# A change to a kernel

A Trainium2 kernel in raw Bass. Each change is traced through the code before it is run; then its result is given, and at the end why.

## The inputs

From the reference program:

~~~python
kernel_name = 'mk_adaln_attn_ffn_d2_seqx_r8_2f8465'
~~~

The reference program's inputs, by name, type and shape:

~~~text
x: float32 [16, 128, 128]
itok_B_0_7: int32 [16]
fside_Bx2_0: float32 [16, 2]
condB_angle: float32 [16]
condB_zX: float32 [16]
condB_zY: float32 [16]
condB_zR: float32 [16]
itok_B_0_2: int32 [16]
L0_cond_weight: float32 [8, 128, 128]
L0_cond_bias: float32 [8, 128]
L0_attn_W_key: float32 [16, 128, 64]
L0_attn_W_query: float32 [16, 128, 64]
L0_attn_W_values: float32 [16, 128, 64]
L0_attn_W_output: float32 [16, 64, 128]
L0_attn_Bias_key: float32 [16, 64]
L0_attn_Bias_query: float32 [16, 64]
L0_attn_Bias_values: float32 [16, 64]
L0_attn_Bias_output: float32 [128]
L0_ffn_Wqkv: float32 [6, 128, 3072]
L0_ffn_q_scale: float32 [6, 64]
L0_ffn_k_scale: float32 [6, 64]
L0_ffn_Wo: float32 [6, 1024, 128]
L0_ffn_ln_g: float32 [6, 128]
L0_ffn_ln_b: float32 [6, 128]
L0_ffn_W1: float32 [6, 128, 682]
L0_ffn_b1: float32 [6, 682]
L0_ffn_W2: float32 [6, 341, 128]
L0_ffn_b2: float32 [6, 128]
L1_attn_Wq: float32 [128, 128]
L1_attn_Wk: float32 [128, 128]
L1_attn_Wv: float32 [128, 256]
L1_attn_Wg: float32 [128, 256]
L1_attn_Wgk1: float32 [128, 16]
L1_attn_Wgk2: float32 [16, 128]
L1_attn_bgk2: float32 [128]
L1_attn_Wo: float32 [256, 128]
L1_attn_rms_w: float32 [64]
L1_cond2_expert_wi: float32 [4, 128, 512]
L1_cond2_expert_wo: float32 [4, 512, 128]
L1_cond2_share_wi: float32 [3, 128, 512]
L1_cond2_share_wo: float32 [3, 512, 128]
L1_cond2_gate_vecs: float32 [3, 4]
L1_cond2_gate_w1: float32 [512, 128]
L1_cond2_gate_w2: float32 [128, 4]
L1_ffn_Wg: float32 [128, 8]
L1_ffn_bg: float32 [8]
L1_ffn_W1: float32 [8, 128, 128]
L1_ffn_b1: float32 [8, 128]
L1_ffn_W2: float32 [8, 128, 128]
L1_ffn_b2: float32 [8, 128]
~~~

## The kernel

This version passes the check below. Parts that the changes do not touch are left out, as marked.

~~~python
from contextlib import ExitStack
import numpy as np
import concourse.bass as bass
from concourse import mybir
F32 = mybir.dt.float32
BF16 = mybir.dt.bfloat16
I32 = mybir.dt.int32
ALU = mybir.AluOpType
ACT = mybir.ActivationFunctionType
AX = mybir.AxisListType
B = 16
P = 128
N = B * P
HALF = P // 2
CH = 4
CW = CH * P
NCH = B // CH
HEADS, HD = 16, 64
# ... lines 19 to 23 left out
DEPTH = 6
LOCAL = DEPTH * TICKS
WINDOW = 32
INNER = int(P * 4 * 2 / 3)
FCH = [(0, P), (P, P), (2 * P, INNER - 2 * P)]
SUBJ = 8
# ... lines 30 to 33 left out
SIDE, WIN = 16, 32
TILES = P // SIDE
QUADS = P // WIN
RG_STEPS = TILES // 2
# ... lines 38 to 48 left out
PI_BELOW = 3.1415925
GLH, GLK, GLV, RANK = 4, 32, 64, 16
# ... lines 51 to 58 stand in the diff
FFN_FIRST, FFN_EVERY = TICKS // NCH + L_PROJ, TICKS // NCH
F_SHIFT, F_MEAN, F_SQUARE, F_VAR, F_SPREAD, F_GATE, F_GELU, F_UP, F_DOWN = 0, 1, 2, 3, 5, 6, 10, 11, 14
SLOTS = LOCAL + L_PROJ + FFN_EVERY + 2
LOAD_UP, LOAD_DOWN = 17, 20
SLOT_V = ((0, 1), (0, 0), (1, 1))
BAND = 2 * WINDOW
# ... lines 65 to 85 left out
class Semaphores:
    def __init__(self, sem):
# ... lines 88 to 96 left out
        self.consts_set = sem("consts_set")
# ... lines 98 to 106 left out
        self.out_ready = sem("out_ready")
        self.out_stored = sem("out_stored")
        self.out_turned = sem("out_turned")
# ... lines 110 to 132 left out
        self.rg_consts = sem("rg_consts")
# ... lines 134 to 162 left out
        self.g_added = sem("g_added")
        self.g_steps = sem("g_steps")
# ... lines 165 to 173 left out
        self.g_rms = sem("g_rms")
        self.g_sg = sem("g_sg")
# ... lines 176 to 196 stand in the diff
        self.m_hot = sem("m_hot")
        self.m_up = sem("m_up")
        self.m_masked = sem("m_masked")
        self.m_y = sem("m_y")
# ... lines 201 to 203 left out
        self.m_gelu = sem("m_gelu")
        self.m_added = sem("m_added")
# ... lines 206 to 234 left out
        self.added = sem("attn_added")
def build(nc, d, out):
    with ExitStack() as ctx:
        def sb(name, shape, dt=F32):
            return ctx.enter_context(nc.sbuf_tensor(name, shape, dt))
        def sem(name):
            return ctx.enter_context(nc.semaphore(name))
        bank = [ctx.enter_context(nc.psum_tensor(f"bank{i}", [P, 512], F32)) for i in range(6)]
        scores = ctx.enter_context(nc.psum_tensor("scores", [P, 2, 512], F32))
        qk_ps = bank[0:2]
# ... lines 245 to 253 left out
        XT = sb("XT", [P, N])
        ZT = sb("ZT", [P, N])
        ident = sb("ident", [P, P])
# ... lines 257 to 262 left out
        ones = sb("ones", [P, P])
# ... lines 264 to 281 left out
        sq = [sb(f"sq{i}", [P, 512]) for i in range(2)]
# ... lines 283 to 286 left out
        qn = [qn_pair[:, i, :] for i in range(2)]
# ... lines 288 to 290 left out
        t2 = [t2_pair[:, i, :] for i in range(2)]
        qr_pair = sb("qr_pair", [P, 2, 512])
        qr = [qr_pair[:, i, :] for i in range(2)]
        qkT = [sb(f"qkT{i}", [P, 512]) for i in range(2)]
# ... lines 295 to 301 left out
        on = [sb(f"on{i}", [P, GV]) for i in range(2)]
# ... lines 303 to 308 left out
        step = sb("step", [P, 3, B])
# ... lines 310 to 325 left out
        xf = [sb(f"xf{i}", [P, CW]) for i in range(2)]
# ... lines 327 to 333 left out
        mask_wide, pick_wide = t1[0][:, 0:BAND], oT[1][0:ME, 0:ME * P]
# ... lines 335 to 352 left out
        e_up_w = sb("e_up_w", [P, 4 * F])
        e_spare = rg_win[:, :, :, :].rearrange("p b g w -> p (b g w)")
        e_down_w, e_sel = e_spare[:, 0:4 * F], (e_spare[:, 4 * F:8 * F], e_spare[:, 8 * F:12 * F])
# ... lines 356 to 362 left out
        rg_line = e_up_w[:, 0:4 * B * TILES]
        rg_centre = e_up_w[:, 512:512 + 2 * B * RG_GROUPS].rearrange("p (i n) -> p i n", i=2)
# ... lines 365 to 388 stand in the diff
            return e_down_w[:, e * F:(e + 1) * F].rearrange("p (j e) -> p j e", j=FJ) if e < 4 \
                else share_down[:, e - 4, :, :]
# ... lines 391 to 395 left out
        def over(ap, shape, axis):
            return ap.unsqueeze(axis).to_broadcast(shape)
# ... lines 398 to 400 left out
        def _(sp):
# ... lines 402 to 455 left out
            def load_up(up):
                sp.dma_start(w1[:, :], up).then_inc(s.wffn_loaded, 16)
            def load_down(dn):
                sp.dma_start(w2[:, 0:2, :], dn[0:2 * P, :].rearrange("(j p) e -> p j e", p=P))\
# ... lines 460 to 466 stand in the diff
            sp.wait_ge(s.rg_params, 64)
            for b in range(B):
                sp.wait_ge(a.added, b + 1)
# ... lines 470 to 487 left out
            sp.dma_start(share_down[:, :, :, :],
                         d["L1_cond2_share_wo"].rearrange("e (j p) f -> p e j f", p=P)).then_inc(s.e_loaded, 16)
            sp.dma_start(gw1[:, :, :], d["L1_cond2_gate_w1"].rearrange("(k p) f -> p k f", p=P))\
                .then_inc(s.e_loaded, 16)
            sp.dma_start(gw2[:, :], d["L1_cond2_gate_w2"]).then_inc(s.e_loaded, 16)
            sp.dma_start(typew[:, :], d["L1_cond2_gate_vecs"].rearrange("t e -> (t e)").partition_broadcast(P))\
# ... lines 494 to 500 stand in the diff
            for t in range(LOCAL + 32):
# ... lines 502 to 534 left out
                if l and l < DEPTH and t % TICKS == LOAD_DOWN:
                    sp.wait_ge(s.lf_y, l * NCH)
                    load_down(d["L0_ffn_W2"][l])
            sp.wait_ge(a.y_ready, B + LOCAL)
            sp.dma_start(m_w1[:, :].rearrange("p (e i) -> p e i", e=ME), d["L1_ffn_W1"].rearrange("e p i -> p e i"))\
# ... lines 540 to 549 stand in the diff
        def ends(kind, u):
# ... lines 551 to 935 left out
        def ffn_step(u):
            c, step = divmod(u - FFN_FIRST, FFN_EVERY)
            return (c, step) if 0 <= c < DEPTH * NCH else (None, None)
        def ffn_last(u):
            c, step = divmod(u - FFN_FIRST - F_DOWN - 2, FFN_EVERY)
# ... lines 941 to 946 stand in the diff
                pe.wait_ge(a.pT_moved, TICKS + t)
                pe.wait_ge(a.v_moved, TICKS + min(u - 1 - L_V, LOCAL - 1) + 1)
                for r in range(2):
                    mm = pe.transpose(pTl_ps[:, r * P:(r + 1) * P], pr[t % 2][:, r * P:(r + 1) * P], ident[:, :])
# ... lines 951 to 1057 left out
            def down(c, j):
                l, w = c // NCH, FCH[j][1]
                if j == 0:
                    pe.wait_ge(s.lf_gated, 3 * c + 3)
                    pe.wait_ge(s.wffn_loaded, l * 48 + 48)
                mm = pe.matmul(ffn_ps[:, :], w2[0:w, j, :], hg[j][0:w, :], start=(j == 0), stop=(j == 2))
                if j == 2:
                    mm.then_inc(s.lf_y, 1)
# ... lines 1066 to 1087 left out
        def dve_local(dve):
            def tables(l):
# ... lines 1090 to 1094 left out
                for f in range(2):
                    mine, other = slice(f * HD // 2, (f + 1) * HD // 2), slice((1 - f) * HD // 2, (2 - f) * HD // 2)
# ... lines 1097 to 1137 left out
            def state(c):
                l, at = c // NCH, slice(c % NCH * CW, (c % NCH + 1) * CW)
# ... lines 1140 to 1146 stand in the diff
                if live(t) and bursts(u - 1):
                    dve.wait_ge(a.v_ready, TICKS + t + 1)
# ... lines 1149 to 1168 left out
                if live(t) and t % GROUPS == GROUPS - 1:
                    b = t // GROUPS
                    dve.wait_ge(a.y_ready, B + t + 1)
                    at = slice(b % B * P, (b % B + 1) * P)
# ... lines 1173 to 1204 left out
                if live(t):
# ... lines 1206 to 1208 left out
                    dve.tensor_reduce(ss[t % 2][:, :, 0], heads(sq[t % 2][:, :]), AX.X, ALU.add).then_inc(a.summed, 1)
                    if t >= 2:
                        dve.wait_ge(a.rs_ready, t - 1)
                    dve.wait_ge(a.summed, t + 1)
# ... lines 1213 to 1218 stand in the diff
                    if live(u - L_PROB):
                        dve.wait_ge(a.o_ready, TICKS + u - L_PROB + 1)
                    dve.wait_ge(a.exp_ready, TICKS + t - 1)
                    dve.tensor_reduce(negmax[t % 2][:, :].rearrange("p (r a) -> p r a", r=2),
                                      sl_ps.rearrange("p r (a k) -> p r a k", a=2), AX.X, ALU.max, negate=True)\
                        .then_inc(a.negmax_ready, 1)
        def act_local(act):
# ... lines 1226 to 1245 left out
            for u in range(SLOTS):
# ... lines 1247 to 1252 left out
                if live(t):
# ... lines 1254 to 1256 left out
                    for h in range(GH):
                        ex = act.activation(pr[t % 2][:, h * BAND:(h + 1) * BAND],
                                            sl_ps[:, h // 2, h % 2 * BAND:(h % 2 + 1) * BAND],
                                            ACT.Exp, bias=negmax[t % 2][:, h:h + 1],
                                            scale=1.0, accum_out=sums[t % 2][:, h:h + 1])
# ... lines 1262 to 1277 left out
                if live(t) and not bursts(u - 1):
                    act.wait_ge(a.pT_ready, TICKS + t + 1)
                    act.wait_ge(a.o_ready, TICKS + t - 1)
                    act.copy(pT[t % 2][:, 0:GB], pTl_ps).then_inc(a.pT_moved, 1)
                t = u - L_TURN
                if live(t) and not bursts(u):
# ... lines 1284 to 1289 stand in the diff
                        act.wait_ge(s.lf_state, (b - B) // CH + 1)
                    if b >= 2:
                        act.wait_ge(a.v_ready, TICKS + u - GROUPS)
                    shift(xs[b % 2], ZT[:, b % B * P:(b % B + 1) * P], s.xs_ready)
# ... lines 1294 to 1332 left out
        def gla_pe(pe, c):
            at = bass.ds(c * CW, CW)
# ... lines 1335 to 1392 left out
            def ordered(ins):
                step_no[0] += 1
                ins.then_inc(s.g_steps, 1)
                dve.wait_ge(s.g_steps, c * GLA_STEPS + step_no[0])
# ... lines 1397 to 1439 left out
            def masked(j):
                k = c * CH + j
                dve.wait_ge(s.g_a, k + 1)
                if j >= 2:
                    dve.wait_ge(s.g_o, k - 1)
                dve.tensor_tensor(ga[j % 2][:, :].rearrange("p (h c t) -> p h c t", h=GLH, c=2),
                                  scores[:, j % 2, :].rearrange("p (c h t) -> p h c t", h=GLH, c=2),
                                  over(gmask[:, :].rearrange("p (c t) -> p c t", c=2), [P, GLH, 2, HALF], 1),
                                  ALU.mult).then_inc(s.g_masked, 1)
# ... lines 1449 to 1471 left out
        def gla_act(act, c):
# ... lines 1473 to 1482 left out
            act.activation(seqs_of(ge[:, :])[:, :, 0:HALF], seqs_of(gn[:, :])[:, :, 0:HALF], ACT.Exp,
                           scale=1.0 / GATE_NORM).then_inc(s.g_exp, 1)
# ... lines 1485 to 1511 left out
        def gla_pool(pool, c):
            for j in range(CH):
# ... lines 1514 to 1705 stand in the diff
                              ALU.is_equal).then_inc(s.m_equal, 1)
            dve.wait_ge(s.m_equal, c + 1)
            ordered(dve.tensor_tensor(by_seq(m_logits[:, :]), by_seq(m_logits[:, :]), over(m_rank[:, :], [P, CH, ME], 1),
# ... lines 1709 to 1732 stand in the diff
            pe.wait_ge(s.const_loaded, 16 * 7)
            for c in range(NCH):
# ... lines 1735 to 1754 left out
            pe.wait_ge(s.rg_consts, 9)
            pe_local(pe)
            pe.wait_ge(s.lf_state, DEPTH * NCH)
            pe.wait_ge(s.x_final, NCH)
# ... lines 1759 to 1779 stand in the diff
            dve.memset(ones[:, :], 1.0).then_inc(s.rg_consts, 1)
            dve.memset(mean_w[:, :], 1.0 / P).then_inc(s.rg_consts, 1)
            dve.memset(xs[0][HALF:P, 0:1], 0.0).then_inc(s.rg_consts, 1)
            dve.memset(xs[1][HALF:P, 0:1], 0.0).then_inc(s.rg_consts, 1)
            for i in range(2):
                dve.memset(xf[i][HALF:P, :].rearrange("p (b t) -> p b t", b=CH)[:, :, 0:1], 0.0)\
                    .then_inc(s.rg_consts, 1)
            rigid_phase(dve)
# ... lines 1788 to 1794 stand in the diff
            for c in range(2):
                dve.wait_ge(s.cond_turned, c + 1)
                dve.tensor_copy(condT[:, 4 * c:4 * c + 4, 0:P], scores[:, c, :].rearrange("p (s o) -> p s o", s=4))\
# ... lines 1798 to 1810 left out
            for c in range(NCH):
                at = slice(c * CW, (c + 1) * CW)
                dve.wait_ge(s.lf_state, (DEPTH - 1) * NCH + c + 1)
                dve.tensor_tensor(XT[:, at], XT[:, at], ZT[:, at], ALU.add).then_inc(s.x_final, 1)
            dve.wait_ge(s.x_final, NCH)
# ... lines 1816 to 1836 stand in the diff
            act.dma_start(offset[:, :, :], d["fside_Bx2_0"].partition_broadcast(P)).then_inc(s.rg_params, 16)
# ... lines 1838 to 1843 left out
            act_local(act)
# ... lines 1845 to 1870 stand in the diff
    half = np.arange(0, HD, 2, dtype=np.float64)
    freqs = tok[:, None] / 10000.0 ** (half / HD)[None, :]
    scale = ((half + 0.4 * HD) / (1.4 * HD))[None, :] ** ((tok - P // 2) / (WINDOW // 2))[:, None]
    two = lambda t: np.concatenate([t, t], 1)
    qk = np.stack([8.0 * two(scale), 1.0 / two(scale)], 1)
# ... lines 1876 to 1920 left out
~~~

## The check

Each version is built for the chip and then run in the instruction-level simulator with its race detector on. The run must end, and the outputs must be finite and agree with the reference within bounds. A version can fail by a data race, a semaphore race, a deadlock, NaN or inf, wrong values, a read of memory that it has not written, or a refusal by the build. The simulator fills memory that was never written with NaN and refuses most reads of bytes that still belong to an earlier tile. The race detector takes semaphore waits and drains, with what follows from them, as order. Queue order serves between TensorE's matmuls and transposes, except in the row-tile case below; on another engine it does not order a compute instruction's write after an earlier compute instruction's read, whatever the distance. It also counts as data races, when nothing orders them, two engines on one PSUM bank and 32-partition quadrant, reads included; two matmuls from different row tiles of one tiling mode into one bank and quadrant; and two Pool instructions in which different Q7 cores both read or both write the same 16 partitions, the cores being counted from each operand's start partition. A wait on an engine's compute instruction covers its earlier compute instructions. Most reads of SBUF or PSUM bytes last written under another tensor's name are refused, padding included.

## Change 1, to the kernel above

~~~diff
--- before.py
+++ after.py
@@ -51,8 +51,9 @@
 GATE_NORM = 16.0
 GLA_STEPS = 6 + 3 + 1 + 2 * CH
 TYPES, F, FJ, NEXP = 3, 512, 4, 7
-E_FREE, E_DOWN = 2, 10
+PAIRS, JOBS, MJOBS = B // 2, 5 * B, NCH * 8
 ME = 8
+M_FIRST = 60
 D_PREP, D_QKV, D_NORM, D_ROPE, D_TURN = 1, 2, 3, 4, 5
 D_V, D_SCORE, D_EXP, D_REC, D_PROB, D_OUT, D_PROJ = 6, 6, 7, 8, 9, 10, 11
 L_QKV, L_ROPE, L_TURN, L_SCORE, L_V, L_EXP, L_PROB, L_PROJ = 1, 2, 3, 4, 4, 5, 6, 7
@@ -176,21 +177,20 @@
         self.g_v_moved = sem("g_v_moved")
         self.x_final = sem("x_final")
         self.e_loaded = sem("e_loaded")
-        self.e_first = sem("e_first")
         self.e_gate_made = sem("e_gate_made")
         self.e_gate_read = sem("e_gate_read")
         self.e_steps = sem("e_steps")
+        self.e_mixed = sem("e_mixed")
         self.e_arg = sem("e_arg")
         self.e_exp = sem("e_exp")
-        self.e_scales = sem("e_scales")
+        self.e_typed = sem("e_typed")
+        self.m_zeroed = sem("m_zeroed")
         self.e_chosen = sem("e_chosen")
         self.e_up = sem("e_up")
         self.e_relu = sem("e_relu")
         self.e_moved = sem("e_moved")
         self.e_down = sem("e_down")
-        self.e_scaled = sem("e_scaled")
         self.m_loaded = sem("m_loaded")
-        self.m_copied = sem("m_copied")
         self.m_logit = sem("m_logit")
         self.m_onehot = sem("m_onehot")
         self.m_turned = sem("m_turned")
@@ -365,24 +365,22 @@
         rg_near = e_up_w[:, 1024:1024 + 2 * B * RG_GROUPS].rearrange("p (i n) -> p i n", i=2)
         rg_spot = e_up_w[:, 1536:1536 + B * RG_GROUPS]
         gw1, gw2 = l0_biases[:, 3 * F:].rearrange("p (k f) -> p k f", k=4), sb("gw2", [P, 4])
-        first = sb("first", [P, B])
-        gate_h = xf[0][:, 0:NEXP * FJ * B]
-        gate_in, gate_hid = sb("gate_in", [P, 4 * B]), sb("gate_hid", [P, B])
-        gate_p, gate_max, gate_diag = sb("gate_p", [B, 4]), sb("gate_max", [B, 1]), sb("gate_diag", [B, 4 * B])
+        gate_in, gate_hid = sb("gate_in", [P, 4, 2]), sb("gate_hid", [P, 2])
+        gate_p, gate_max = sb("gate_p", [P, 2, 4]), sb("gate_max", [P, 2])
         typew, typem = sb("typew", [P, TYPES * 4]), sb("typem", [P, TYPES])
         typei, etype = sb("typei", [P, B], I32), sb("etype", [1, B], I32)
         typef, is_type = sb("typef", [P, B]), sb("is_type", [P, B, TYPES])
-        pick, expw = sb("pick", [P, 4 * B]), sb("expw", [P, 4 * B])
-        scale5 = sb("scale5", [P, B, 5])
-        e_scale = [sb(f"e_scale{i}", [P, 5]) for i in range(2)]
+        pick = sb("pick", [P, TYPES * B])
+        type_scale = sb("type_scale", [P, B, 2])
         e_h = t1
         m_w1, m_w2 = wv, wo[:, :, :].rearrange("p c e -> p (c e)")
-        m_pick = sb("m_pick", [ME, ME * P], BF16)
-        m_b2 = sb("m_b2", [ME, P])
-        m_hotT, m_hot16 = qkT[0][0:ME, :], sb("m_hot16", [ME, CW], BF16)
+        m_pick = sb("m_pick", [P, ME * P], BF16)
+        m_b2 = sb("m_b2", [P, P])
+        m_hotT = qkT[0]
+        m_hot16 = [sb("m_hot16", [P, CW], BF16)[:, :], e_spare[:, 12 * F:12 * F + CW // 2].bitcast(BF16)]
         m_gate, m_gate_b, m_rank = sb("m_gate", [P, ME]), sb("m_gate_b", [P, ME]), sb("m_rank", [P, ME])
         m_logits, m_hot, m_max = sb("m_logits", [P, CH * ME]), sb("m_hot", [P, CH * ME]), sb("m_max", [P, CH])
-        m_src, m_g, m_h = sq[0], t2, qn
+        m_g, m_h = t2, qn
         def up_of(e):
             return e_up_w[:, e * F:(e + 1) * F] if e < 4 else share_up[:, (e - 4) * F:(e - 3) * F]
         def down_of(e):
@@ -460,7 +458,7 @@
                     .then_inc(s.wffn_loaded, 16)
                 sp.dma_start(w2[0:FCH[2][1], 2, :], dn[2 * P:INNER, :]).then_inc(s.wffn_loaded, 16)
             load_up(d["L0_ffn_W1"][0])
-            sp.wait_ge(s.consts_set, 4)
+            sp.wait_ge(s.consts_set, 7)
             sp.wait_ge(s.rg_params, 48)
             sp.dma_start(rg_images.rearrange("(p r n) -> p r n", p=P, r=5), over(rg_zero, [P, 5, RG_SIZE // P // 5], 1))\
                 .then_inc(s.rg_params, 16)
@@ -494,7 +492,7 @@
                 .then_inc(s.e_loaded, 16)
             sp.dma_start(typei[:, :], d["itok_B_0_2"].partition_broadcast(P)).then_inc(s.e_loaded, 16)
             sp.dma_start(etype[:, :], d["itok_B_0_2"].unsqueeze(0)).then_inc(s.e_loaded, 16)
-            sp.dma_start(m_b2[:, :], d["L1_ffn_b2"]).then_inc(s.m_loaded, 16)
+            sp.dma_start(m_b2[0:ME, :], d["L1_ffn_b2"]).then_inc(s.m_loaded, 16)
             sp.dma_start(m_gate[:, :], d["L1_ffn_Wg"]).then_inc(s.m_loaded, 16)
             sp.dma_start(m_gate_b[:, :], d["L1_ffn_bg"].partition_broadcast(P)).then_inc(s.m_loaded, 16)
             sp.dma_start(m_rank[:, :], d["c_rank"]).then_inc(s.m_loaded, 16)
@@ -540,10 +538,11 @@
                 .then_inc(s.m_loaded, 16)
             sp.dma_start(m_w2.rearrange("p (e i) -> p e i", e=ME), d["L1_ffn_W2"].rearrange("e p i -> p e i"))\
                 .then_inc(s.m_loaded, 16)
-            sp.wait_ge(s.out_ready, 4)
-            sp.dma_start(out.rearrange("b t f -> t b f"), ZT[:, :].rearrange("p (b f) -> p b f", b=B))\
-                .then_inc(s.out_stored, 16)
-            sp.wait_ge(s.out_stored, 16)
+            for c in range(NCH):
+                sp.wait_ge(s.out_ready, c + 1)
+                sp.dma_start(out[CH * c:CH * (c + 1)].rearrange("b t f -> t b f"),
+                             ZT[:, c * CW:(c + 1) * CW].rearrange("p (b f) -> p b f", b=CH)).then_inc(s.out_stored, 16)
+            sp.wait_ge(s.out_stored, 16 * NCH)
         def starts(kind, u):
             t = u - D_PREP
             return t // GROUPS if runs(kind, u, D_PREP) and t % GROUPS == 0 else None
@@ -941,6 +940,31 @@
             return c if step == 0 and 0 <= c < DEPTH * NCH else None
         def bursts(u):
             return ffn_step(u)[1] == F_GELU
+        def types_dve(dve):
+            step_no = [0]
+            def ordered(ins):
+                step_no[0] += 1
+                ins.then_inc(s.e_steps, 1)
+                dve.wait_ge(s.e_steps, step_no[0])
+            dve.wait_ge(s.e_loaded, 16 * 9)
+            tw = typew[:, :].rearrange("p (t e) -> p t e", t=TYPES)
+            ordered(dve.tensor_reduce(typem[:, :], tw, AX.X, ALU.max))
+            ordered(dve.tensor_tensor(tw, tw, over(typem[:, :], [P, TYPES, 4], 2), ALU.subtract))
+            ordered(dve.tensor_scalar(typew[:, :], typew[:, :], 10.0, None, ALU.mult))
+            dve.sem_inc(s.e_arg, 1)
+            ordered(dve.tensor_copy(typef[:, :], typei[:, :]))
+            for t in range(TYPES):
+                ordered(dve.tensor_scalar(is_type[:, :, t], typef[:, :], float(t), None, ALU.is_equal))
+            dve.wait_ge(s.e_exp, 1)
+            ordered(dve.tensor_reduce(typem[:, :], tw, AX.X, ALU.add))
+            ordered(dve.reciprocal(typem[:, :], typem[:, :]))
+            ordered(dve.tensor_tensor(tw, tw, over(typem[:, :], [P, TYPES, 4], 2), ALU.mult))
+            by_type = pick[:, :].rearrange("p (b t) -> p b t", b=B)
+            for i in range(2):
+                ordered(dve.tensor_tensor(by_type, is_type[:, :, :], over(typew[:, i:i + 11:5], [P, B, TYPES], 1),
+                                          ALU.mult))
+                dve.tensor_reduce(type_scale[:, :, i], by_type, AX.X, ALU.add).then_inc(s.e_typed, 1)
+                dve.wait_ge(s.e_typed, i + 1)
         def pe_local(pe):
             def turn_probs(t, u):
                 pe.wait_ge(a.p_scaled, TICKS + t + 1)
@@ -1140,7 +1164,6 @@
                 dve.wait_ge(s.lf_y, c + 1)
                 dve.scalar_tensor_tensor(ZT[:, at], ffn_ps[:, :], cols[:, R_B2 + l:R_B2 + l + 1], ZT[:, at],
                                          ALU.add, ALU.add).then_inc(s.lf_state, 1)
-            dve.wait_ge(s.consts_set, 4)
             tables(0)
             for u in range(SLOTS):
                 t = u - L_EXP
@@ -1213,6 +1236,8 @@
                     dve.tensor_reduce(ssc[t % 2][:, :], ss[t % 2][:, :, :], AX.X, ALU.max).then_inc(a.clamped, 1)
                 if u % TICKS == TICKS // 2 and u // TICKS + 1 < DEPTH:
                     tables(u // TICKS + 1)
+                if u == LOCAL + L_PROJ + 2:
+                    types_dve(dve)
                 t = u - L_SCORE
                 if live(t):
                     dve.wait_ge(a.sc_ready, TICKS + t + 1)
@@ -1284,6 +1309,9 @@
                     act.wait_ge(a.qkT_ready, TICKS + t + 1)
                     act.wait_ge(a.sc_ready, TICKS + t - 1)
                     act.copy(qkT[t % 2][:, :], turn_ps[:, :]).then_inc(a.qkT_moved, 1)
+                if u == LOCAL + L_PROJ + 2:
+                    act.wait_ge(s.e_arg, 1)
+                    act.activation(typew[:, :], typew[:, :], ACT.Exp).then_inc(s.e_exp, 1)
                 if live(u) and u % GROUPS == 0:
                     b = u // GROUPS
                     if b >= B:
@@ -1514,192 +1542,224 @@
                 k = c * CH + j
                 pool.wait_ge(s.g_mean, k + 1)
                 pool.tensor_tensor(grs[j % 2][:, :], gss[j % 2][:, :], neg_half[:, 0:GLH], ALU.pow).then_inc(s.g_rms, 1)
-        def gate_pe(pe):
+        def gate_at(n):
+            i, step = divmod(n - 10, 10)
+            return (i, step) if n >= 10 else (None, None)
+        def experts_pe(pe):
+            hid_ps, logit_ps = scores[:, 1, 0:2], scores[:, 1, 8:16]
+            def up(n):
+                b, x = divmod(n, 5)
+                if x == 0:
+                    pe.wait_ge(s.e_chosen, 2 * b + 2)
+                if n >= 2:
+                    pe.wait_ge(s.e_relu, n - 1)
+                w = e_sel[b % 2][:, x * F:(x + 1) * F] if x < 2 else up_of(2 + x)
+                for j in range(FJ):
+                    mm = pe.matmul(bank[n % 2][:, j * P:(j + 1) * P], w[:, j * P:(j + 1) * P], XT[:, b * P:(b + 1) * P],
+                                   start=True, stop=True)
+                mm.then_inc(s.e_up, 1)
+            def down(n):
+                b, x = divmod(n, 5)
+                pe.wait_ge(s.e_relu, n + 1)
+                if x == 0 and b >= 4:
+                    pe.wait_ge(s.e_moved, b - 3)
+                w = e_sel[b % 2][:, (2 + x) * F:(3 + x) * F].rearrange("p (j e) -> p j e", j=FJ) if x < 2 \
+                    else down_of(2 + x)
+                part = max(x - 1, 0) * P
+                for j in range(FJ):
+                    mm = pe.matmul(bank[2 + b % 4][:, part:part + P], w[:, j, :], e_h[n % 2][:, j * P:(j + 1) * P],
+                                   start=(x != 1 and j == 0), stop=(x != 0 and j == FJ - 1))
+                mm.then_inc(s.e_down, 1)
+            def hidden(i):
+                pe.wait_ge(s.e_gate_read, 4 * i + 2)
+                for k in range(4):
+                    mm = pe.matmul(hid_ps, gw1[:, k, :], gate_in[:, k, :], start=(k == 0), stop=(k == 3))
+                mm.then_inc(s.e_gate_made, 1)
+            def logits(i):
+                pe.wait_ge(s.e_gate_read, 4 * i + 3)
+                for u in range(2):
+                    mm = pe.matmul(logit_ps[:, 4 * u:4 * u + 4], gate_hid[:, u:u + 1].to_broadcast([P, P]), gw2[:, :],
+                                   start=True, stop=True)
+                mm.then_inc(s.e_gate_made, 1)
             pe.wait_ge(s.e_loaded, 16 * 9)
-            pe.wait_ge(s.e_first, 1)
-            for e in range(NEXP):
-                for j in range(FJ):
-                    at = (e * FJ + j) * B
-                    mm = pe.matmul(bank[0][:, at:at + B], up_of(e)[:, j * P:(j + 1) * P], first[:, :],
-                                   start=True, stop=True)
-            mm.then_inc(s.e_gate_made, 1)
-            pe.wait_ge(s.e_gate_read, 1)
-            for e in range(NEXP):
-                for j in range(FJ):
-                    at = (e * FJ + j) * B
-                    mm = pe.matmul(bank[1][:, e * B:(e + 1) * B], down_of(e)[:, j, :], gate_h[:, at:at + B],
-                                   start=(j == 0), stop=(j == FJ - 1))
-            mm.then_inc(s.e_gate_made, 1)
-            pe.wait_ge(s.e_gate_read, 3)
-            for k in range(4):
-                mm = pe.matmul(bank[2][:, 0:B], gw1[:, k, :], gate_in[:, k * B:(k + 1) * B], start=(k == 0),
-                               stop=(k == 3))
-            mm.then_inc(s.e_gate_made, 1)
-            pe.wait_ge(s.e_gate_read, 4)
-            pe.matmul(bank[3][0:B, 0:4], gate_hid[:, :], gw2[:, :], start=True, stop=True).then_inc(s.e_gate_made, 1)
-            pe.wait_ge(s.e_gate_read, 5)
-            pe.matmul(bank[4][:, 0:4 * B], ones[0:B, :], gate_diag[:, :], start=True, stop=True)\
-                .then_inc(s.e_gate_made, 1)
-        def gate_dve(dve):
+            up(0)
+            for n in range(JOBS):
+                if n + 1 < JOBS:
+                    up(n + 1)
+                down(n)
+                i, step = gate_at(n)
+                if step == 2:
+                    hidden(i)
+                if step == 4:
+                    logits(i)
+                if n == M_FIRST:
+                    moe_logits(pe, 0)
+                if n == M_FIRST + 4:
+                    moe_turn(pe, 0)
+            pe.wait_ge(s.m_loaded, 16 * 6)
+            hidden(PAIRS - 1)
+            moe_up(pe, 0)
+            logits(PAIRS - 1)
+        def relu_dve(dve, n):
+            b, x = divmod(n, 5)
+            dve.wait_ge(s.e_up, n + 1)
+            dve.wait_ge(s.e_relu, n)
+            if n >= 2:
+                dve.wait_ge(s.e_down, n - 1)
+            if x < 2:
+                dve.tensor_scalar(e_h[n % 2][:, :], bank[n % 2][:, :], type_scale[:, b, x:x + 1], 0.0, ALU.mult, ALU.max)\
+                    .then_inc(s.e_relu, 1)
+            else:
+                dve.tensor_scalar(e_h[n % 2][:, :], bank[n % 2][:, :], 0.0, None, ALU.max).then_inc(s.e_relu, 1)
+        def experts_dve(dve):
             step_no = [0]
             def ordered(ins):
                 step_no[0] += 1
-                ins.then_inc(s.e_steps, 1)
-                dve.wait_ge(s.e_steps, step_no[0])
-            dve.wait_ge(s.g_added, NCH)
-            dve.tensor_copy(first[:, :].unsqueeze(2), XT[:, :].rearrange("p (b t) -> p b t", b=B)[:, :, 0:1])\
-                .then_inc(s.e_first, 1)
-            dve.wait_ge(s.e_loaded, 16 * 9)
-            tw = typew[:, :].rearrange("p (t e) -> p t e", t=TYPES)
-            ordered(dve.tensor_reduce(typem[:, :], tw, AX.X, ALU.max))
-            ordered(dve.tensor_tensor(tw, tw, over(typem[:, :], [P, TYPES, 4], 2), ALU.subtract))
-            ordered(dve.tensor_scalar(typew[:, :], typew[:, :], 10.0, None, ALU.mult))
-            dve.sem_inc(s.e_arg, 1)
-            dve.wait_ge(s.e_exp, 1)
-            ordered(dve.tensor_reduce(typem[:, :], tw, AX.X, ALU.add))
-            ordered(dve.reciprocal(typem[:, :], typem[:, :]))
-            ordered(dve.tensor_tensor(tw, tw, over(typem[:, :], [P, TYPES, 4], 2), ALU.mult))
-            ordered(dve.tensor_copy(typef[:, :], typei[:, :]))
-            for t in range(TYPES):
-                ins = dve.tensor_scalar(is_type[:, :, t], typef[:, :], float(t), None, ALU.is_equal)
-                ordered(ins)
-            for i in range(2):
-                ordered(dve.tensor_tensor(pick[:, 0:B * TYPES].rearrange("p (b t) -> p b t", b=B), is_type[:, :, :],
-                                          over(typew[:, i:i + 11:5], [P, B, TYPES], 1), ALU.mult))
-                ordered(dve.tensor_reduce(scale5[:, :, i], pick[:, 0:B * TYPES].rearrange("p (b t) -> p b t", b=B),
-                                          AX.X, ALU.add))
-            ordered(dve.memset(expw[:, :], 0.0))
-            ew = expw[:, :].rearrange("p (e b) -> p e b", e=4)
-            for t in range(TYPES):
-                for i in range(2):
-                    ordered(dve.scalar_tensor_tensor(ew[:, t + i, :], is_type[:, :, t], typew[:, 5 * t + i:5 * t + i + 1],
-                                                     ew[:, t + i, :], ALU.mult, ALU.add))
-            dve.wait_ge(s.e_gate_made, 1)
-            dve.tensor_scalar(gate_h[:, :], bank[0][:, 0:NEXP * FJ * B], 0.0, None, ALU.max).then_inc(s.e_gate_read, 1)
-            dve.wait_ge(s.e_gate_made, 2)
-            ordered(dve.tensor_tensor(pick[:, 0:4 * B], bank[1][:, 0:4 * B], expw[:, :], ALU.mult))
-            dve.tensor_reduce(gate_in[:, 0:B], pick[:, 0:4 * B].rearrange("p (e b) -> p b e", e=4), AX.X, ALU.add)\
-                .then_inc(s.e_gate_read, 1)
-            dve.tensor_copy(gate_in[:, B:4 * B], bank[1][:, 4 * B:7 * B]).then_inc(s.e_gate_read, 1)
-            dve.wait_ge(s.e_gate_made, 3)
-            dve.tensor_scalar(gate_hid[:, :], bank[2][:, 0:B], 0.0, None, ALU.max).then_inc(s.e_gate_read, 1)
-            dve.wait_ge(s.e_gate_made, 4)
-            ordered(dve.tensor_reduce(gate_max[:, :], bank[3][0:B, 0:4], AX.X, ALU.max))
-            ordered(dve.tensor_scalar(gate_p[:, :], bank[3][0:B, 0:4], gate_max[:, :], None, ALU.subtract))
-            dve.sem_inc(s.e_arg, 1)
-            dve.wait_ge(s.e_exp, 2)
-            ordered(dve.tensor_reduce(gate_max[:, :], gate_p[:, :], AX.X, ALU.add))
-            ordered(dve.reciprocal(gate_max[:, :], gate_max[:, :]))
-            ordered(dve.tensor_scalar(gate_p[:, :], gate_p[:, :], gate_max[:, :], None, ALU.mult))
-            dve.tensor_tensor(gate_diag[:, :].rearrange("p (b k) -> p b k", b=B), over(gate_p[:, :], [B, B, 4], 1),
-                              over(ident[0:B, 0:B], [B, B, 4], 2), ALU.mult).then_inc(s.e_gate_read, 1)
-            dve.wait_ge(s.e_gate_made, 5)
-            ga_ = bank[4][:, 0:4 * B].rearrange("p (b k) -> p b k", b=B)
-            ordered(dve.tensor_copy(scale5[:, :, 2:5], ga_[:, :, 1:4]))
-            dve.tensor_tensor(scale5[:, :, 0:2], scale5[:, :, 0:2], ga_[:, :, 0:1].to_broadcast([P, B, 2]), ALU.mult)\
-                .then_inc(s.e_scales, 1)
-        def gate_act(act):
-            act.wait_ge(s.e_arg, 1)
-            act.activation(typew[:, :], typew[:, :], ACT.Exp).then_inc(s.e_exp, 1)
-            act.wait_ge(s.e_arg, 2)
-            act.activation(gate_p[:, :], gate_p[:, :], ACT.Exp).then_inc(s.e_exp, 1)
-        def experts_pe(pe, i):
-            def up(u, x):
-                job = i * 10 + u * 5 + x
-                parity = (u * 5 + x) % 2
-                if x == 0:
-                    pe.wait_ge(s.e_chosen, i * 4 + u * 2 + 2)
-                pe.wait_ge(s.e_relu, job - 1 + E_FREE)
-                w = e_sel[u][:, x * F:(x + 1) * F] if x < 2 else up_of(2 + x)
-                for j in range(FJ):
-                    mm = pe.matmul(bank[parity][:, j * P:(j + 1) * P], w[:, j * P:(j + 1) * P],
-                                   XT[:, bass.ds((i * 2 + u) * P, P)], start=True, stop=True)
-                mm.then_inc(s.e_up, 1)
-            def down(u, x):
-                job = i * 10 + u * 5 + x
-                parity = (u * 5 + x) % 2
-                pe.wait_ge(s.e_relu, job + 1 + E_FREE)
-                if x == 0:
-                    pe.wait_ge(s.e_moved, i * 2 + u - 1 + E_FREE)
-                w = e_sel[u][:, (2 + x) * F:(3 + x) * F].rearrange("p (j e) -> p j e", j=FJ) if x < 2 else down_of(2 + x)
-                for j in range(FJ):
-                    mm = pe.matmul(bank[2 + u][:, 0:P], w[:, j, :], e_h[parity][:, j * P:(j + 1) * P],
-                                   start=(x == 0 and j == 0), stop=(x == 4 and j == FJ - 1))
-                mm.then_inc(s.e_down, 1)
-            jobs = [(u, x) for u in range(2) for x in range(5)]
-            up(*jobs[0])
-            for n, job in enumerate(jobs):
-                if n + 1 < len(jobs):
-                    up(*jobs[n + 1])
-                down(*job)
-        def experts_relu(eng, i, mine):
-            for u in range(2):
-                for x in range(5):
-                    job, parity = i * 10 + u * 5 + x, (u * 5 + x) % 2
-                    if parity != mine:
-                        continue
-                    eng.wait_ge(s.e_up, job + 1)
-                    eng.wait_ge(s.e_relu, job + E_FREE)
-                    eng.wait_ge(s.e_down, job - 1 + E_DOWN)
-                    if x <= 1:
-                        eng.wait_ge(s.e_scaled, i * 2 + u + 1)
-                    if mine:
-                        eng.tensor_scalar(e_h[parity][:, :], bank[parity][:, :], e_scale[u][:, x:x + 1], 0.0,
-                                          ALU.mult, ALU.max).then_inc(s.e_relu, 1)
-                    else:
-                        eng.activation(e_h[parity][:, :], bank[parity][:, :], ACT.Relu,
-                                       scale=e_scale[u][:, x:x + 1]).then_inc(s.e_relu, 1)
-                if mine:
-                    eng.wait_ge(s.e_down, i * 10 + u * 5 + 5 + E_DOWN)
-                    eng.tensor_copy(ZT[:, bass.ds((i * 2 + u) * P, P)], bank[2 + u][:, 0:P]).then_inc(s.e_moved, 1)
-        def experts_scale(dve, i):
-            for u in range(2):
-                dve.tensor_copy(e_scale[u][:, :].unsqueeze(1), scale5[:, bass.ds(i * 2 + u, 1), :])\
-                    .then_inc(s.e_scaled, 1)
-        def experts_pool(pool, i):
-            for u in range(2):
-                b = i * 2 + u
-                pool.wait_ge(s.e_down, b * 5 - 8 + E_DOWN)
-                who = pool.value_load(etype[0:1, bass.ds(b, 1)], min_val=0, max_val=TYPES - 1)
-                pool.tensor_copy(e_sel[u][:, 0:2 * F], e_up_w[:, bass.ds(who * F, 2 * F)]).then_inc(s.e_chosen, 1)
-                pool.tensor_copy(e_sel[u][:, 2 * F:4 * F], e_down_w[:, bass.ds(who * F, 2 * F)]).then_inc(s.e_chosen, 1)
-        def moe_pe(pe, c):
-            pe.wait_ge(s.m_copied, c + 1)
+                ins.then_inc(s.g_steps, 1)
+                dve.wait_ge(s.g_steps, NCH * GLA_STEPS + step_no[0])
+            def first_token(b):
+                dve.wait_ge(s.e_down, 5 * b + 5)
+                dve.tensor_copy(gate_in[:, :, b % 2], bank[2 + b % 4][:, 0::P]).then_inc(s.e_gate_read, 1)
+            def hidden(i):
+                dve.wait_ge(s.e_gate_made, 2 * i + 1)
+                dve.tensor_scalar(gate_hid[:, :], scores[:, 1, 0:2], 0.0, None, ALU.max).then_inc(s.e_gate_read, 1)
+            def logits(i):
+                dve.wait_ge(s.e_gate_made, 2 * i + 2)
+                logit = scores[:, 1, 8:16].rearrange("p (u k) -> p u k", u=2)
+                ordered(dve.tensor_reduce(gate_max[:, :], logit, AX.X, ALU.max))
+                dve.tensor_tensor(gate_p[:, :, :], logit, over(gate_max[:, :], [P, 2, 4], 2), ALU.subtract)\
+                    .then_inc(s.e_gate_read, 1)
+            def combine(i):
+                dve.wait_ge(s.e_exp, i + 2)
+                ordered(dve.tensor_reduce(gate_max[:, :], gate_p[:, :, :], AX.X, ALU.add))
+                ordered(dve.reciprocal(gate_max[:, :], gate_max[:, :]))
+                ordered(dve.tensor_tensor(gate_p[:, :, :], gate_p[:, :, :], over(gate_max[:, :], [P, 2, 4], 2), ALU.mult))
+                for k in range(4):
+                    for u in range(2):
+                        b = 2 * i + u
+                        to, part, by = ZT[:, b * P:(b + 1) * P], bank[2 + b % 4][:, k * P:(k + 1) * P], gate_p[:, u, k:k + 1]
+                        if k:
+                            dve.wait_ge(s.e_mixed, 6 * i + 2 * k - 1 + u)
+                            mix = dve.scalar_tensor_tensor(to, part, by, to, ALU.mult, ALU.add)
+                        else:
+                            mix = dve.tensor_scalar(to, part, by, None, ALU.mult)
+                        mix.then_inc(s.e_mixed if k < 3 else s.e_moved, 1)
+            dve.wait_ge(s.e_typed, 2)
+            for n in range(1, JOBS, 2):
+                relu_dve(dve, n)
+                if n % 10 == 7:
+                    first_token(2 * (n // 10))
+                i, step = gate_at(n)
+                if step == 1:
+                    first_token(2 * i + 1)
+                if step == 3:
+                    hidden(i)
+                if step == 5:
+                    logits(i)
+                if step == 7:
+                    combine(i)
+                if n == M_FIRST + 1:
+                    moe_choose(dve, 0)
+                if n == M_FIRST + 5:
+                    moe_hot(dve, 0)
+            first_token(B - 1)
+            hidden(PAIRS - 1)
+            logits(PAIRS - 1)
+            combine(PAIRS - 1)
+        def experts_act(act):
+            def soften(i):
+                act.wait_ge(s.e_gate_read, 4 * i + 4)
+                act.activation(gate_p[:, :, :], gate_p[:, :, :], ACT.Exp).then_inc(s.e_exp, 1)
+            for n in range(0, JOBS, 2):
+                b, x = divmod(n, 5)
+                act.wait_ge(s.e_up, n + 1)
+                if n:
+                    act.wait_ge(s.e_relu, n)
+                    act.wait_ge(s.e_down, n - 1)
+                if x < 2:
+                    act.wait_ge(s.e_typed, 2)
+                act.activation(e_h[n % 2][:, :], bank[n % 2][:, :], ACT.Relu,
+                               scale=type_scale[:, b, x:x + 1] if x < 2 else 1.0).then_inc(s.e_relu, 1)
+                i, step = gate_at(n)
+                if step == 6:
+                    soften(i)
+            soften(PAIRS - 1)
+        def choose(pool, b):
+            if b >= 2:
+                pool.wait_ge(s.e_down, b * 5 - 8)
+            who = pool.value_load(etype[0:1, b:b + 1], min_val=0, max_val=TYPES - 1)
+            pool.tensor_copy(e_sel[b % 2][:, 0:2 * F], e_up_w[:, bass.ds(who * F, 2 * F)]).then_inc(s.e_chosen, 1)
+            pool.tensor_copy(e_sel[b % 2][:, 2 * F:4 * F], e_down_w[:, bass.ds(who * F, 2 * F)]).then_inc(s.e_chosen, 1)
+        def chunk(c):
+            return slice(c * CW, (c + 1) * CW)
+        def spot_of(c):
+            return scores[:, min(c, 1), :]
+        def y_of(c):
+            return scores[:, 0, :] if c % 2 == 0 else bank[5][:, :]
+        def moe_logits(pe, c):
+            pe.wait_ge(s.e_moved, CH * c + CH)
+            if c == 1:
+                pe.wait_ge(s.e_gate_read, 4 * PAIRS)
             for j in range(CH):
-                mm = pe.matmul(bank[0][:, j * ME:(j + 1) * ME], m_src[:, j * P:(j + 1) * P], m_gate[:, :],
-                               start=True, stop=True)
+                mm = pe.matmul(spot_of(c)[:, j * ME:(j + 1) * ME], ZT[:, (CH * c + j) * P:(CH * c + j + 1) * P],
+                               m_gate[:, :], start=True, stop=True)
             mm.then_inc(s.m_logit, 1)
+        def moe_turn(pe, c):
             pe.wait_ge(s.m_onehot, c + 1)
             for j in range(CH):
-                mm = pe.transpose(bank[1][0:ME, j * P:(j + 1) * P], m_hot[:, j * ME:(j + 1) * ME], ident[:, :])
+                mm = pe.transpose(spot_of(c)[0:ME, j * P:(j + 1) * P], m_hot[:, j * ME:(j + 1) * ME], ident[:, :])
             mm.then_inc(s.m_turned, 1)
-            pe.wait_ge(s.m_hot, 2 * c + 2)
-            y = scores[:, 0, :]
-            pe.matmul(y, m_b2[:, :], m_hotT[:, :], start=True, stop=False)
-            def up(e):
-                if e >= 2:
-                    pe.wait_ge(s.m_masked, c * ME + e - 1)
-                pe.matmul(bank[2 + e % 2][:, :], m_w1[:, e * P:(e + 1) * P], m_src[:, :], start=True, stop=True)
-                pe.matmul(bank[4 + e % 2][:, :], m_pick[:, e * P:(e + 1) * P], m_hot16[:, :], start=True, stop=True)\
-                    .then_inc(s.m_up, 1)
-            up(0)
-            for e in range(ME):
-                if e + 1 < ME:
-                    up(e + 1)
-                pe.wait_ge(s.m_masked, c * ME + e + 1)
-                mm = pe.matmul(y, m_w2[:, e * P:(e + 1) * P], m_h[e % 2][:, :], start=False, stop=(e == ME - 1))
-            mm.then_inc(s.m_y, 1)
-        def moe_dve(dve, c):
-            at = bass.ds(c * CW, CW)
+        def moe_up(pe, k):
+            c, e = divmod(k, ME)
+            if e == 0:
+                pe.wait_ge(s.m_hot, 2 * c + 2)
+            if k >= 2:
+                pe.wait_ge(s.m_masked, k - 1)
+            pe.matmul(bank[k % 2][:, :], m_w1[:, e * P:(e + 1) * P], ZT[:, chunk(c)], start=True, stop=True)
+            pe.matmul(bank[2 + k % 2][:, :], m_pick[:, e * P:(e + 1) * P], m_hot16[c % 2], start=True, stop=True)\
+                .then_inc(s.m_up, 1)
+        def moe_pe(pe):
+            def down(k):
+                c, e = divmod(k, ME)
+                if e == 0:
+                    if c >= 2:
+                        pe.wait_ge(s.m_added, c - 1)
+                    pe.matmul(y_of(c), m_b2[:, :], m_hotT[:, :], start=True, stop=False)
+                pe.wait_ge(s.m_masked, k + 1)
+                mm = pe.matmul(y_of(c), m_w2[:, e * P:(e + 1) * P], m_h[k % 2][:, :], start=False, stop=(e == ME - 1))
+                if e == ME - 1:
+                    mm.then_inc(s.m_y, 1)
+            def turn_out(c):
+                pe.wait_ge(s.m_added, c + 1)
+                pe.wait_ge(s.e_moved, B)
+                if c:
+                    pe.wait_ge(s.out_ready, c)
+                for j in range(CH):
+                    mm = pe.transpose(bank[4][:, j * P:(j + 1) * P], XT[:, (CH * c + j) * P:(CH * c + j + 1) * P],
+                                      ident[:, :])
+                mm.then_inc(s.out_turned, 1)
+            for k in range(MJOBS):
+                c, e = divmod(k, ME)
+                if k + 1 < MJOBS:
+                    moe_up(pe, k + 1)
+                down(k)
+                if e == 1 and c + 1 < NCH:
+                    moe_logits(pe, c + 1)
+                if e == 5 and c + 1 < NCH:
+                    moe_turn(pe, c + 1)
+                if e == 3 and c:
+                    turn_out(c - 1)
+            turn_out(NCH - 1)
+        def moe_choose(dve, c):
             step_no = [0]
             def ordered(ins):
                 step_no[0] += 1
                 ins.then_inc(s.m_steps, 1)
                 dve.wait_ge(s.m_steps, c * 3 + step_no[0])
             by_seq = lambda ap: ap.rearrange("p (b e) -> p b e", b=CH)
-            dve.tensor_copy(m_src[:, :], ZT[:, at]).then_inc(s.m_copied, 1)
+            dve.wait_ge(s.m_loaded, 16 * 6)
             dve.wait_ge(s.m_logit, c + 1)
-            ordered(dve.tensor_tensor(by_seq(m_logits[:, :]), by_seq(bank[0][:, 0:CH * ME]),
+            ordered(dve.tensor_tensor(by_seq(m_logits[:, :]), by_seq(spot_of(c)[:, 0:CH * ME]),
                                       over(m_gate_b[:, :], [P, CH, ME], 1), ALU.add))
             ordered(dve.tensor_reduce(m_max[:, :], by_seq(m_logits[:, :]), AX.X, ALU.max))
             dve.tensor_tensor(by_seq(m_logits[:, :]), by_seq(m_logits[:, :]), over(m_max[:, :], [P, CH, ME], 2),
@@ -1709,24 +1769,49 @@
                                       ALU.mult))
             dve.tensor_reduce(m_max[:, :], by_seq(m_logits[:, :]), AX.X, ALU.max).then_inc(s.m_first, 1)
             dve.wait_ge(s.m_first, c + 1)
+            if c:
+                dve.wait_ge(s.m_turned, c)
             dve.tensor_tensor(by_seq(m_hot[:, :]), by_seq(m_logits[:, :]), over(m_max[:, :], [P, CH, ME], 2),
                               ALU.is_equal).then_inc(s.m_onehot, 1)
+        def moe_hot(dve, c):
+            dve.wait_ge(s.m_zeroed, 2)
             dve.wait_ge(s.m_turned, c + 1)
-            dve.tensor_copy(m_hotT[:, :], bank[1][0:ME, :]).then_inc(s.m_hot, 1)
-            dve.tensor_copy(m_hot16[:, :], bank[1][0:ME, :]).then_inc(s.m_hot, 1)
-            for e in range(ME):
-                dve.wait_ge(s.m_gelu, c * ME + e + 1)
-                dve.tensor_tensor(m_h[e % 2][:, :], m_g[e % 2][:, :], bank[4 + e % 2][:, :], ALU.mult)\
+            dve.tensor_copy(m_hotT[0:ME, :], spot_of(c)[0:ME, :]).then_inc(s.m_hot, 1)
+            dve.tensor_copy(m_hot16[c % 2][0:ME, :], spot_of(c)[0:ME, :]).then_inc(s.m_hot, 1)
+        def moe_dve(dve):
+            def masked(k):
+                dve.wait_ge(s.m_gelu, k + 1)
+                if k >= 2:
+                    dve.wait_ge(s.m_up, k + 1)
+                dve.tensor_tensor(m_h[k % 2][:, :], m_g[k % 2][:, :], bank[2 + k % 2][:, :], ALU.mult)\
                     .then_inc(s.m_masked, 1)
-            dve.wait_ge(s.m_y, c + 1)
-            dve.tensor_tensor(XT[:, at], XT[:, at], scores[:, 0, :], ALU.add).then_inc(s.m_added, 1)
-        def moe_act(act, c):
-            for e in range(ME):
-                act.wait_ge(s.m_up, c * ME + e + 1)
-                if e >= 2:
-                    act.wait_ge(s.m_masked, c * ME + e - 1)
-                act.activation(m_g[e % 2][:, :], bank[2 + e % 2][:, :], ACT.Gelu,
+            def added(c):
+                dve.wait_ge(s.m_y, c + 1)
+                dve.tensor_tensor(XT[:, chunk(c)], XT[:, chunk(c)], y_of(c), ALU.add).then_inc(s.m_added, 1)
+            for k in range(MJOBS):
+                c, e = divmod(k, ME)
+                masked(k)
+                if e == 0 and c:
+                    added(c - 1)
+                if e == 2 and c + 1 < NCH:
+                    moe_choose(dve, c + 1)
+                if e == 6 and c + 1 < NCH:
+                    moe_hot(dve, c + 1)
+            added(NCH - 1)
+        def moe_act(act):
+            def leave(c):
+                act.wait_ge(s.out_turned, c + 1)
+                act.copy(ZT[:, chunk(c)], bank[4][:, :]).then_inc(s.out_ready, 1)
+            for k in range(MJOBS):
+                c, e = divmod(k, ME)
+                act.wait_ge(s.m_up, k + 1)
+                if k >= 2:
+                    act.wait_ge(s.m_masked, k - 1)
+                act.activation(m_g[k % 2][:, :], bank[k % 2][:, :], ACT.Gelu,
                                bias=cols[:, R_MB1 + e:R_MB1 + e + 1]).then_inc(s.m_gelu, 1)
+                if e == 5 and c:
+                    leave(c - 1)
+            leave(NCH - 1)
         @block.tensor
         def _(pe):
             pe.wait_ge(s.x_loaded, 32)
@@ -1759,21 +1844,8 @@
             pe.wait_ge(s.g_loaded, 16 * 17)
             with pe.Fori(0, NCH) as c:
                 gla_pe(pe, c)
-            gate_pe(pe)
-            pe.sem_inc(s.e_down, E_DOWN)
-            with pe.Fori(0, B // 2) as i:
-                experts_pe(pe, i)
-            pe.wait_ge(s.m_loaded, 16 * 6)
-            with pe.Fori(0, NCH) as c:
-                moe_pe(pe, c)
-            pe.wait_ge(s.m_added, NCH)
-            for c in range(NCH):
-                if c >= 2:
-                    pe.wait_ge(s.out_ready, c - 1)
-                for j in range(CH):
-                    mm = pe.transpose(qk_ps[c % 2][:, j * P:(j + 1) * P], XT[:, (CH * c + j) * P:(CH * c + j + 1) * P],
-                                      ident[:, :])
-                mm.then_inc(s.out_turned, 1)
+            experts_pe(pe)
+            moe_pe(pe)
         @block.vector
         def _(dve):
             dve.memset(rows[:, :], 0.0).then_inc(s.rows_zeroed, 1)
@@ -1788,7 +1860,8 @@
             dve.wait_ge(s.const_loaded, 16 * 7)
             dve.tensor_copy(ident16[:, :], ident[:, :]).then_inc(s.rg_consts, 1)
             dve.tensor_copy(local_mask[:, :], mask_wide).then_inc(s.rg_consts, 1)
-            dve.tensor_copy(m_pick[:, :], pick_wide).then_inc(s.rg_consts, 1)
+            dve.wait_ge(s.consts_set, 7)
+            dve.tensor_copy(m_pick[0:ME, :], pick_wide).then_inc(s.rg_consts, 1)
             for c in range(NCH):
                 dve.wait_ge(s.x_turned, c + 1)
                 dve.tensor_copy(XT[:, c * CW:(c + 1) * CW], qk_ps[c % 2][:, :]).then_inc(s.x_state, 1)
@@ -1816,21 +1889,8 @@
             dve.wait_ge(s.g_loaded, 16 * 17)
             with dve.Fori(0, NCH) as c:
                 gla_dve(dve, c)
-            gate_dve(dve)
-            dve.wait_ge(s.e_scales, 1)
-            dve.sem_inc(s.e_relu, E_FREE)
-            dve.sem_inc(s.e_moved, E_FREE)
-            with dve.Fori(0, B // 2) as i:
-                experts_scale(dve, i)
-                experts_relu(dve, i, 1)
-            dve.wait_ge(s.e_moved, B + E_FREE)
-            dve.wait_ge(s.m_loaded, 16 * 6)
-            with dve.Fori(0, NCH) as c:
-                moe_dve(dve, c)
-            dve.wait_ge(s.m_added, NCH)
-            for c in range(NCH):
-                dve.wait_ge(s.out_turned, c + 1)
-                dve.tensor_copy(ZT[:, c * CW:(c + 1) * CW], qk_ps[c % 2][:, :]).then_inc(s.out_ready, 1)
+            experts_dve(dve)
+            moe_dve(dve)
         @block.scalar
         def _(act):
             act.dma_start(angle[:, :], d["condB_angle"].partition_broadcast(P)).then_inc(s.rg_params, 16)
@@ -1845,26 +1905,31 @@
             act.wait_ge(s.lf_state, DEPTH * NCH)
             with act.Fori(0, NCH) as c:
                 gla_act(act, c)
-            gate_act(act)
-            with act.Fori(0, B // 2) as i:
-                experts_relu(act, i, 0)
-            with act.Fori(0, NCH) as c:
-                moe_act(act, c)
+            experts_act(act)
+            moe_act(act)
         @block.gpsimd
         def _(pool):
             pool.memset(neg_half[:, :], -0.5).then_inc(s.consts_set, 1)
             for i in range(2):
                 pool.memset(ss[i][:, :, 1], L2_EPS).then_inc(s.consts_set, 1)
             pool.memset(rg_zero, 0.0).then_inc(s.consts_set, 1)
+            pool.memset(m_pick[:, :], 0.0).then_inc(s.consts_set, 1)
+            pool.memset(m_b2[:, :], 0.0).then_inc(s.consts_set, 1)
+            pool.memset(m_hot16[0], 0.0).then_inc(s.consts_set, 1)
             pool.wait_ge(s.ids_loaded, 16)
             pool.wait_ge(s.cond_state, 4)
             pool_images(pool)
             pool_local(pool)
+            pool.memset(m_hot16[1], 0.0).then_inc(s.m_zeroed, 1)
+            pool.wait_ge(s.e_loaded, 16 * 9)
+            for b in range(2):
+                choose(pool, b)
             with pool.Fori(0, NCH) as c:
                 gla_pool(pool, c)
-            pool.wait_ge(s.e_loaded, 16 * 9)
-            with pool.Fori(0, B // 2) as i:
-                experts_pool(pool, i)
+            pool.wait_ge(s.g_added, NCH)
+            pool.memset(m_hotT[:, :], 0.0).then_inc(s.m_zeroed, 1)
+            for b in range(2, B):
+                choose(pool, b)
 def constants():
     f = np.float32
     tok = np.arange(P)
~~~

### Trace

1. The diff, in order.
- Constants: `E_FREE, E_DOWN` go; `JOBS` = 80, `PAIRS` = 8, `MJOBS` = 32, `M_FIRST` = 60 come.
- Semaphores: `e_first, e_scales, e_scaled, m_copied` go; `e_mixed, e_typed, m_zeroed` come.
- Buffers: gate tiles shrink. `m_pick, m_b2, m_hotT` grow to 128 partitions. `m_hot16` becomes two buffers, one in `e_spare`. `m_src` goes.
- SP: waits `consts_set` 7, fills rows `0:ME` of `m_b2`, and stores in four parts.
- `types_dve` and its Exp move into the local phase.
- Experts, gate and MoE become unrolled loops over banks 0-5 and both `scores` banks.
- Pool: three more memsets, two of `m_zeroed`, and `choose(0)`, `choose(1)` before the GLA loop.
- The engine blocks call the new functions; waits go with the old calls.

2. Are the padded rows written before they are read? Pool counts 1 + 2 + 1 + 3 = 7 on `consts_set`. SP waits for 7 before the `m_b2` load, and DVE waits for 7 before `m_pick[0:ME, :]`. `m_hot16[0]` is zeroed in the same group. `m_hot16[1]` and `m_hotT` raise `m_zeroed` to 2, and `moe_hot` waits for 2. The zero rows then meet finite rows in the 128-row matmuls. The names stay those of the owning tensors. The width of `rg_win` is left out, so columns 6144 to 6400 cannot be checked.

3. Can `types_dve` deadlock against ScalarE? Slot `LOCAL + L_PROJ + 2` is step 2 of the last FFN chunk, inside `SLOTS`. DVE raises `e_arg`, ScalarE answers with `e_exp` in the same slot. After `types_dve` in that slot only the score block remains, which is not live, so ScalarE waits on nothing printed behind it. The FFN lines of ScalarE are left out; the printed order holds no cycle.

4. Relu counts. Job 0 on ScalarE waits `e_up` 1. Job 1 on DVE waits `e_relu` 1, `e_up` 2. Job 40 waits `e_relu` 40 and `e_down` 39; job 79 waits 79 and 78. Each increment of `e_relu` follows the previous one, so no count can be met by the other engine's increment. `up(n)` waits `e_relu` n-1 before it rewrites `bank[n % 2]`.

5. Expert output banks. `bank[2 + b % 4]` takes parts 0, 128, 256 and 384. `x == 1` adds to part 0 before the `start` of `x == 2` clears the bank's bits; the PSUM page of the Trainium skill says a start clears bits, not data, so part 0 survives. `down(20)` (b = 4) waits `e_moved` 1, which `combine(0)` gives at job 17. `down(75)` (b = 15) waits 12, given by `combine(5)` at job 67. No cycle.

6. Gate counts. Pair 0: `first_token(0)` at job 7, `first_token(1)` at 11, `hidden` at 13, `logits` at 15, giving `e_gate_read` 1 to 4. PE waits 2 and 3; ScalarE waits 4 at job 16; `combine(0)` waits `e_exp` 2 at job 17, the types having used 1. At job 17 `first_token(2)` raises it to 5, after PE's `hidden(0)`. Is the later write of `gate_p` ordered after the last mix's read? DVE's next `relu_dve` waits `e_relu` values that pass through ScalarE from a later DVE instruction, which covers the mix.

7. What is missing at the start of `experts_pe`? The old `e_first` came after `g_added` NCH. Now `up(0)` waits only `e_loaded` and `e_chosen` 2, and Pool gives both `e_chosen` before GLA. `up(0)` and `up(1)` then write banks 0 and 1 and read `XT` of b = 0 and, at job 5, b = 1. For b = 2 `e_chosen` 6 brings `g_added` NCH in. Whether the last GLA chunk still has readers on banks 0 and 1 stands in left-out lines, so this stays open.

8. MoE chunk 0, started inside the experts. At job 60 PE runs `moe_logits(pe, 0)`: `pe.wait_ge(s.e_moved, CH * c + CH)` is `e_moved` 4, given at job 27, so `ZT` is ready. The moving operand is `m_gate[:, :]`. SP loads it with `sp.dma_start(m_gate[:, :], d["L1_ffn_Wg"]).then_inc(s.m_loaded, 16)`. Has PE waited for `m_loaded`? `pe.wait_ge(s.m_loaded, 16 * 6)` comes after the whole job loop, past this read. Before the change it stood ahead of `moe_pe`.

9. Can the order come through another engine? DVE's only printed wait on `m_loaded` is in `moe_choose`, which at job 61 waits for it and then for `m_logit`. It raises `m_onehot` only later, so it orders the turn, not the logits. Pool and ScalarE wait on no `m_loaded` in the printed lines. `e_loaded` 144 counts other loads. PE also waits `wffn_loaded` for SP loads issued after `m_gate`; the DMA page of the Trainium skill says completion is not FIFO per issuing engine, so that may not cover `m_gate`. No wait on `m_loaded` itself orders the matmul's read after the DMA's write on the printed lines.

10. The rest of MoE. `moe_up(0)` writes bank 2, last read by `combine(6)`; `hidden(7)` before it waits `e_gate_read` 30, after that. `y_of(1)` is bank 5, read by `combine(7)`; at k = 8 PE has already waited a `m_masked`, which DVE gives after `combine(7)`. `moe_logits(1)` waits `e_gate_read` 32 before `scores[:, 1]`. `turn_out` waits `e_moved` 16 and `out_ready` before bank 4. `masked(k)` waits `m_up` k+1, and `up(k)` is queued behind `down(k-2)`, freeing `m_h`. `m_hotT` is rewritten at e = 6, when its reader at e = 0 is behind a waited `m_up`. SP's part c waits `out_ready` c+1. These close.

11. Weighing. Memory, counts and bank rotation hold. The fault met on every schedule is PE's read of `m_gate` at job 60 without a wait on its load; the data would usually have arrived, so values would likely be right, but a detector that takes only waits as order should report it. Step 7 is a second possible race of the same kind, earlier in time but undecided. The forecast is a data race. The main doubt is whether an unseen wait or the detector's handling of SP's queue orders the `m_gate` load.

Verdict before the run: it fails with a data race (chance of passing: 36 in 100).

### Result

The version passed the check. It also gave the right result on a Trainium2 chip.

## Why change 1 passed

A near version failed with a semaphore race:

~~~text
SemaphoreRace: DVE (I-43433) waits for semaphore $207 m_loaded >= 64, which can be met by SP (I-176) (incremented it to 16), SP (I-177) (incremented it to 32), SP (I-178) (incremented it to 48), SP (I-179) (incremented it to 64) and also by SP (I-178) (incremented it to 48), SP (I-179) (incremented it to 64), SP (I-3078) (incremented it to 80), SP (I-3079) (incremented it to 96): on hardware the wait may pass after either.
~~~

From that version to this one:

~~~diff
--- before.py
+++ after.py
@@ -1758,5 +1758,5 @@
                 dve.wait_ge(s.m_steps, c * 3 + step_no[0])
             by_seq = lambda ap: ap.rearrange("p (b e) -> p b e", b=CH)
-            dve.wait_ge(s.m_loaded, 16 * 4)
+            dve.wait_ge(s.m_loaded, 16 * 6)
             dve.wait_ge(s.m_logit, c + 1)
             ordered(dve.tensor_tensor(by_seq(m_logits[:, :]), by_seq(spot_of(c)[:, 0:CH * ME]),
~~~

The closest place is the DVE wait on the MoE loads, placed by this change inside the experts loop. `m_loaded` receives six DMA increments of 16: `m_b2`, `m_gate`, `m_gate_b`, `m_rank`, then `m_w1` and `m_w2` after `sp.wait_ge(a.y_ready, B + LOCAL)`. In `moe_choose`, `dve.wait_ge(s.m_loaded, 16 * 6)` asks for 96, the full total, so only all six can meet it.

The near version asked for 64 there. Its message names two sets: I-176 to I-179, or I-178, I-179, I-3078 and I-3079. In the second set I-176 and I-177, in printed order `m_b2` and `m_gate`, are missing. The rule comes from the message, and the DMA page agrees: DMA completions are not FIFO per issuing engine, so a partial total that later, unordered loads can help to meet does not say which loads landed.

The larger count does not stall: SP's last two loads wait on local-phase progress, not on the experts.

PE's read of `m_gate` at job 60 precedes its own 96 wait. The detector reported no race there. The printed lines do not show which order it accepted, and the chip's right result does not prove one.

The trace in hindsight. Step 11 went wrong by turning step 9's missing printed wait into the forecast. Steps 8 and 9 rightly saw that `moe_logits(pe, 0)` comes before PE's `pe.wait_ge(s.m_loaded, 16 * 6)` and that DVE's wait does not precede it. Step 9 found that no printed wait on `m_loaded` itself orders the read; step 11 then assumed that nothing else PE waits for gave the detector an order. The run reported no race, but does not say why, so the chip question stays open.

Step 9 also named DVE's wait without counting it. Six increments of 16 make 96; that comparison, with two loads issued much later and no printed wait that orders them after the first four or after DVE's wait, shows before any run that 96 is safe and that a four-load threshold of 64 would be ambiguous. No other step tested a partial count on `m_loaded`.

Step 7's suspicion over banks 0 and 1 was left undecided; the detector reported nothing there either. The counts in steps 4 to 6 stand on recount. Step 6's reason for `gate_p` is loose: after `combine(0)` at job 17, DVE's next relu, job 19, waits on a ScalarE job that waited only for DVE's job 17 relu, issued before the mix. The cover comes at job 21, still before the next write of `gate_p` at job 25; for the last pair it comes through PE's `e_down` 80. Step 1's "Gate tiles shrink" holds for `gate_in` and `gate_hid`, while `gate_p` and `gate_max` grow.

To carry over. When a wait moves earlier and several DMAs share one semaphore, compare its threshold with the sum of all their increments: a smaller value may be met by later loads that are ordered neither after the wait nor after the first ones, and then it does not show that the first ones landed.
